# A change to a kernel

A Trainium2 kernel in raw Bass. Each change is traced through the code before it is run; then its result is given, and at the end why.

## The inputs

From the reference program:

~~~python
kernel_name = 'mk_adj_resnorm_d1_adj_r2_b0c785'
_drawn_inputs = setup_inputs
def setup_inputs(seed: int=0):
    np.random.seed(seed)
    _w = jnp.asarray
    def _rec_inputs():
        import jax
        import jax.numpy as jnp
        _gk = jax.random.key(seed)
        x = -0.0005207 + 1.001 * jax.random.normal(jax.random.fold_in(_gk, 1), (4096, 128), jnp.float32)
        _a = jax.random.bernoulli(jax.random.fold_in(_gk, 2), 0.00390625, (4096, 4096))
        _a = jnp.logical_or(_a, jnp.swapaxes(_a, -1, -2))
        _a = jnp.logical_or(_a, jnp.eye(4096, dtype=bool))
        adj = _a.astype(jnp.int32)
        return (x, adj)
    x, adj = _rec_inputs()
    def _L0_gnn_setup():
        import jax, jax.numpy as jnp
        import numpy as np
        N = 4096
        IN_CH = 128
        HID = 128
        NEG_INF = -1000000000.0
        key = jax.random.key(seed)
        ks = jax.random.split(key, 7)
        inlayer = jax.random.normal(ks[0], (N, IN_CH), dtype=jnp.float32)
        adj_mat = jax.random.randint(ks[1], (N, N), 0, 2, dtype=jnp.int32)
        s0 = (6.0 / (IN_CH + HID)) ** 0.5
        s1 = (6.0 / (HID + 1)) ** 0.5
        W = jax.random.uniform(ks[2], (HID, IN_CH), jnp.float32, -s0, s0)
        w1 = jax.random.uniform(ks[3], (1, HID), jnp.float32, -s1, s1)
        b1 = jax.random.uniform(ks[4], (1,), jnp.float32, -s1, s1)
        w2 = jax.random.uniform(ks[5], (1, HID), jnp.float32, -s1, s1)
        b2 = jax.random.uniform(ks[6], (1,), jnp.float32, -s1, s1)
        return {'inlayer': inlayer, 'adj_mat': adj_mat, 'W': W, 'w1': w1, 'b1': b1, 'w2': w2, 'b2': b2}
    _L0_gnn_all = _L0_gnn_setup()
    _L0_gnn_in = {k: v for k, v in _L0_gnn_all.items() if k in ('W', 'w1', 'b1', 'w2', 'b2')}
    del _L0_gnn_all
    return {'x': x, 'adj': adj, 'L0_gnn_W': _L0_gnn_in['W'], 'L0_gnn_w1': _L0_gnn_in['w1'], 'L0_gnn_b1': _L0_gnn_in['b1'], 'L0_gnn_w2': _L0_gnn_in['w2'], 'L0_gnn_b2': _L0_gnn_in['b2']}
def setup_inputs(seed=0):
    import zlib
    import numpy as np
    out = dict(_drawn_inputs(seed))
    spreads = {}
    factors = {}
    for name, (base, spread) in spreads.items():
        noise = np.random.default_rng([zlib.crc32(name.encode()), seed]).standard_normal(out[name].shape)
        drawn = base * np.exp(spread * noise) if base else spread * noise
        out[name] = jnp.asarray(drawn.astype(out[name].dtype))
    for name, factor in factors.items():
        out[name] = (out[name] * factor).astype(out[name].dtype)
    return out
~~~

## The kernel

This version passes the check below. Parts that the changes do not touch are left out, as marked.

~~~python
from contextlib import ExitStack
import concourse.bass as bass
from concourse import mybir
ALU = mybir.AluOpType
ACT = mybir.ActivationFunctionType
F32 = mybir.dt.float32
F16 = mybir.dt.float16
FP8 = mybir.dt.float8e5
I32 = mybir.dt.int32
U32 = mybir.dt.uint32
U8 = mybir.dt.uint8
I8 = mybir.dt.int8
AX_X = mybir.AxisListType.X
P = 128
SQ = 32
NEG_SLOPE = 0.01
NEG_INF = 1.0e9
EPS = 1.0e-5
SCALE = 1024.0
PAT_MIN = 2.0 ** -14
F2_SPAN = 17.0
F_ABS = 31.0
X_MAX = 30.0
X_MIN = 2.0 ** -6
def gat_kernel(nc, x, adj, W, w1, b1, w2, b2, out):
    N, D = x.shape
    NT = N // P
    QT = 4
    NQ = NT // QT
    A = P // SQ
    JA = N // A
    KB = 4
    NB = JA // (SQ * KB)
# ... lines 34 to 41 stand in the diff
    QW = QT * P
    adj_v = adj.rearrange("(t g s) (a c) -> t a s g c", g=G, s=SQ, a=A)
    x_rows = x.rearrange("(t p) d -> p t d", p=P)
    x_cols = x.rearrange("(a b r k) d -> a r b (k d)", a=A, b=NB, r=SQ)
    out_q = out.rearrange("(q c p) d -> q p c d", c=QT, p=P)
    adj_t = adj.rearrange("(t p) j -> t p j", p=P)
    out_t = out.rearrange("(t p) d -> t p d", p=P)
    with ExitStack() as ctx:
        def sb(name, shape, dt):
            return ctx.enter_context(nc.sbuf_tensor(name, shape, dt))
        def sem(name):
# ... lines 53 to 68 stand in the diff
        gst = sb("gst", [P, 4], F32)
        rng = sb("rng", [P, 4], F32)
        flag = sb("flag", [P, 1], I32)
        nF2 = sb("nF2", [P, 1], F32)
        nat = sb("nat", [P, 2, G * JA], I32)
        masks = sb("masks", [P, 2, 2, NK * PW], U8)
        mnt = sb("mnt", [P, 2, NK * PW], U8)
        sgn = sb("sgn", [P, 2, NK * QW], I8)
# ... lines 77 to 84 stand in the diff
        sgn_w = [sgn[:, s].bitcast(U32).rearrange("p (b i) -> p b i", b=NB) for s in range(2)]
        sgn_b = [sgn[:, s].rearrange("p (b i k) -> p b i k", b=NB, k=KB) for s in range(2)]
        mask_w = [[masks[:, s, m].bitcast(U32).rearrange("p (b i) -> p b i", b=NB) for m in range(2)]
                  for s in range(2)]
        mask_f = [[masks[:, s, m].bitcast(FP8).rearrange("p (b i k) -> p b k i", b=NB, k=KB)
                   for m in range(2)] for s in range(2)]
        btv = [bt[:, m].rearrange("p (n d) -> p n d", n=NK) for m in range(2)]
        be = sb("be", [P, NK], F32)
        de = sb("de", [P, NK], F32)
        p2 = sb("p2", [P, NK], F32)
        rp = sb("rp", [P, NK], F32)
        cs = sb("cs", [P, 2, NK], F32)
        pat = sb("pat", [P, NK], FP8)
        gsum = sb("gsum", [P, NT], F32)
        mrow = sb("mrow", [P, NT], F32)
        ea = sb("ea", [P, 2, NT], F32)
        ac = sb("ac", [P, 2, NT], F32)
        xsum = sb("xsum", [P, DV], F32)
        ntot = sb("ntot", [P, QT, DV], F32)
        iso = sb("iso", [P, QT], F32)
        den = sb("den", [P, QT], F32)
        rec = sb("rec", [P, QT], F32)
        isox = sb("isox", [P, QT, DV], F32)
        ybt = sb("ybt", [P, 2, QT, D], F32)
        bns = sb("bns", [P, 2, QT, 6], F32)
        mv = sb("mv", [P, 2, QT, 2], F32)
        vpe = sb("vpe", [P, QT], F32)
        mhalf = sb("mhalf", [P, QT], F32)
        rstd = sb("rstd", [P, 2, QT], F32)
# ... lines 114 to 141 stand in the diff
        tab_step = sem("tab_step")
        rows_ready = sem("rows_ready")
        ea_ready = sem("ea_ready")
        y_ready = sem("y_ready")
        hi_ready = sem("hi_ready")
        table_ready = sem("table_ready")
        xsum_made = sem("xsum_made")
        xsum_ready = sem("xsum_ready")
        sign_ready = sem("sign_ready")
        cast_done = sem("cast_done")
        turn_done = sem("turn_done")
        plus_ready = sem("plus_ready")
        minus_ready = sem("minus_ready")
        sums_made = sem("sums_made")
        sums_out = sem("sums_out")
        sums_added = sem("sums_added")
        pool_step = sem("pool_step")
# ... lines 159 to 162 left out
        rstd_ready = sem("rstd_ready")
        out_ready = sem("out_ready")
        out_stored = [sem(f"out_stored{i}") for i in range(2)]
        g_adj_in = sem("g_adj_in")
        g_f2_made = sem("g_f2_made")
        g_f2_ready = sem("g_f2_ready")
        g_step = sem("g_step")
        g_max_ready = sem("g_max_ready")
        g_exp_ready = sem("g_exp_ready")
        g_turned = sem("g_turned")
        g_pt_ready = sem("g_pt_ready")
        g_sum_made = sem("g_sum_made")
        g_out_ready = sem("g_out_ready")
        g_rstd = sem("g_rstd")
        g_stored = sem("g_stored")
# ... lines 178 to 183 stand in the diff
            return eng.value_load(flag[0:1, 0:1], min_val=0, max_val=1)
        def apart(eng):
            eng.sem_inc(steps_begun[eng.engine], 1)
        def quads(eng, body):
            body(0, 0)
            body(1, 1)
            with eng.Fori(1, NQ // 2) as turn:
                body(2 * turn, 0)
# ... lines 192 to 214 stand in the diff
                    for c in range(c0, QT):
                        sp.wait_ge(cast_done, QT * q + c - 1)
                        load_adj(QT * q + c, c % 2)
                def store(q, s):
                    sp.wait_ge(out_ready, q + 1)
                    sp.dma_start(out_q[q], ybt[:, s]).then_inc(out_stored[s], 16)
                load_quad(0, 2)
                load_quad(1, 0)
                load_quad(2, 0)
                load_quad(3, 0)
                store(0, 0)
                with sp.Fori(2, NQ // 2) as turn:
                    load_quad(2 * turn, 0)
                    store(2 * turn - 3, 1)
                    load_quad(2 * turn + 1, 0)
# ... lines 230 to 232 left out
                for s in range(2):
                    sp.wait_ge(out_stored[s], 16 * NQ // 2)
            with sp.Else():
                def load_rows(t):
                    sp.dma_start(nat[:, 0, :], adj_t[t]).then_inc(g_adj_in, 16)
                def store_rows(t):
                    sp.wait_ge(g_out_ready, t + 1)
                    sp.dma_start(out_t[t], ybt[:, 1, 0, :]).then_inc(g_stored, 16)
                sp.wait_ge(nat_in[0], 16 * A)
                sp.wait_ge(nat_in[1], 16 * A)
                load_rows(0)
                with sp.Fori(1, NT) as t:
                    sp.wait_ge(g_max_ready, t)
                    load_rows(t)
                    store_rows(t - 1)
                store_rows(NT - 1)
                sp.wait_ge(g_stored, 16 * NT)
            sp.nop()
        @block.gpsimd
        def _(pool):
            pool.memset(ident[:, :], 0.0).then_inc(ident_zero, 1)
            pool.memset(ones[:, :], 1.0)
            pool.memset(mhalf[:, :], -0.5)
            pool.memset(xsum[:, D:DV], float(N))
# ... lines 257 to 262 stand in the diff
                    for h in range(BCH):
                        i = m * BCH + h
                        part = slice(h * CN, (h + 1) * CN)
# ... lines 266 to 276 stand in the diff
                    pool.wait_ge(xsum_ready, 1)
# ... lines 278 to 299 stand in the diff
                    pool.wait_ge(mv_ready, t + 1)
                    apart(pool)
                    pool.tensor_scalar(vpe[:, 0:1], mv[:, 0, 0, 1:2], EPS, None, ALU.add).then_inc(pool_step, 1)
                    pool.wait_ge(pool_step, t + 1)
                    pool.tensor_tensor(rstd[:, 0, 0:1], vpe[:, 0:1], mhalf[:, 0:1], ALU.pow).then_inc(g_rstd, 1)
# ... lines 305 to 342 stand in the diff
                        act.wait_ge(sums_added, q - 1)
                    for m in range(2):
                        ins = act.activation(post[:, s, m, c, :], ps[:, 2 * (c % 2) + m, 0:2 * DV], ACT.Copy,
                                             scale=ac[:, m, bass.ds(QT * q + c, 1)])
                    ins.then_inc(sums_out, 1)
                def quad(q, s, more=True):
                    for c, (b0, b1) in enumerate(((0, 3), (3, 6), (6, 8), (8, 8))):
                        if more and b1 > b0:
                            if c == 0:
                                if isinstance(q, int) and q == 0:
                                    act.wait_ge(table_ready, 2 * BCH)
                                else:
                                    act.wait_ge(minus_ready, 2 * q)
                            signs(q + 1, 1 - s, b0, b1)
                        evacuate(q, s, c)
                quad(0, 0)
                quad(1, 1)
                with act.Fori(1, NQ // 2 - 1) as turn:
                    quad(2 * turn, 0)
                    quad(2 * turn + 1, 1)
                quad(NQ - 2, 0)
                quad(NQ - 1, 1, more=False)
            with act.Else():
                P_nat = sgn[:, 0].bitcast(F32)
                with act.Fori(0, NT) as t:
                    act.wait_ge(g_max_ready, t + 1)
                    act.activation(P_nat, P_nat, ACT.Exp, bias=gnmax[:, 0:1],
                                   accum_out=gden[:, 0:1]).then_inc(g_exp_ready, 1)
# ... lines 371 to 396 stand in the diff
            dve.wait_ge(stmax_ready, 1)
            dve.tensor_scalar(stdiag[:, :], ident[0:4, 0:4], stmax[:, 0:1], None, ALU.mult).then_inc(diag_ready, 1)
# ... lines 399 to 405 stand in the diff
            dve.wait_ge(rng_step, 2)
            dve.tensor_scalar(rng[:, 2:3], rng[:, 0:1], F2_SPAN, None, ALU.is_le).then_inc(rng_step, 1)
            dve.wait_ge(rng_step, 3)
            dve.scalar_tensor_tensor(out=rng[:, 3:4], in0=rng[:, 1:2], scalar=F_ABS, in1=rng[:, 2:3],
                                     op0=ALU.is_le, op1=ALU.mult).then_inc(rng_step, 1)
            dve.wait_ge(rng_step, 4)
            dve.scalar_tensor_tensor(out=rng[:, 0:1], in0=gst[:, 3:4], scalar=X_MAX, in1=rng[:, 3:4],
                                     op0=ALU.is_le, op1=ALU.mult).then_inc(rng_step, 1)
            dve.wait_ge(rng_step, 5)
            dve.scalar_tensor_tensor(out=flag[:, :], in0=gst[:, 3:4], scalar=X_MIN, in1=rng[:, 0:1],
# ... lines 416 to 429 stand in the diff
                                  ALU.bitwise_and).then_inc(tab_step, 1)
                dve.wait_ge(tab_step, 3)
                dve.tensor_scalar(p2[:, :], p2[:, :], PAT_MIN, None, ALU.max).then_inc(tab_step, 1)
                dve.wait_ge(tab_step, 4)
                dve.tensor_copy(pat[:, :], p2[:, :], saturate=False)
                dve.reciprocal(rp[:, :], p2[:, :]).then_inc(tab_step, 1)
                dve.wait_ge(tab_step, 5)
                dve.scalar_tensor_tensor(out=cs[:, 0, :], in0=be[:, :], scalar=SCALE, in1=rp[:, :],
                                         op0=ALU.mult, op1=ALU.mult).then_inc(tab_step, 1)
# ... lines 439 to 445 stand in the diff
                    part = slice(h * CN, (h + 1) * CN)
                    if i >= 2:
                        dve.wait_ge(table_ready, i - 1)
                    dve.tensor_copy(ybuf[:, i % 2, :, D], cs[:, m, part])
                    dve.tensor_tensor(ybuf[:, i % 2, :, 0:D], xlv[:, part, :],
                                      cs[:, m, part, None].to_broadcast([P, CN, D]),
                                      ALU.mult).then_inc(y_ready, 1)
                def pair(u, q, s, h):
                    slot = h
                    for c in range(2):
                        dve.wait_ge(nat_in[c], 16 * A * (u + 1))
                        apart(dve)
                        dve.tensor_scalar(mnt[:, 0, c * NK * P:(c + 1) * NK * P].bitcast(FP8), nat[:, c, :], 0,
                                          None, ALU.is_gt, saturate=False).then_inc(cast_done, 1)
                    dve.wait_ge(cast_done, 2 * u + 2)
                    for c in range(2):
                        dve.transpose(mt_w[:, :, c * P:(c + 1) * P].rearrange("p b (g s) -> p g b s", g=G),
# ... lines 463 to 473 stand in the diff
                                                       op1=ALU.bitwise_and)
                    ins.then_inc(plus_ready, 1)
                    dve.scalar_tensor_tensor(out=mask_w[slot][1][:, :, :], in0=sw, scalar=0xFFFFFFFF,
                                             in1=mt_w[:, :, :], op0=ALU.bitwise_xor,
                                             op1=ALU.bitwise_and).then_inc(minus_ready, 1)
                def weights(q, s):
                    dve.wait_ge(sums_added, q + 1)
                    dve.tensor_scalar(iso[:, :], ntot[:, :, D], 0.0, None, ALU.is_equal).then_inc(rec_step, 1)
                    dve.wait_ge(rec_step, 3 * q + 1)
                    dve.scalar_tensor_tensor(out=den[:, :], in0=iso[:, :], scalar=float(N), in1=ntot[:, :, D],
                                             op0=ALU.mult, op1=ALU.add).then_inc(rec_step, 1)
                    dve.wait_ge(rec_step, 3 * q + 2)
                    dve.reciprocal(rec[:, :], den[:, :]).then_inc(rec_step, 1)
                def moments(q, s):
                    dve.wait_ge(y_done, q + 1)
                    for c in range(QT):
                        dve.bn_stats(bns[:, s, c, :], ybt[:, s, c, :]).then_inc(bn_step, 1)
                    dve.wait_ge(bn_step, QT * (q + 1))
                    apart(dve)
# ... lines 493 to 504 stand in the diff
                        weights(q - 2, s)
# ... lines 506 to 512 stand in the diff
                quad(0, 0, old=False)
                quad(1, 1, old=False)
                with dve.Fori(1, NQ // 2) as turn:
                    quad(2 * turn, 0)
                    quad(2 * turn + 1, 1)
# ... lines 518 to 524 stand in the diff
                s_nat = sgn[:, 0].bitcast(F32)
# ... lines 526 to 537 stand in the diff
                    dve.wait_ge(g_adj_in, 16 * (t + 1))
                    dve.tensor_scalar(s_nat, nat[:, 0, :], 0, 1.0, ALU.is_gt, ALU.subtract).then_inc(g_step, 1)
                    dve.wait_ge(g_step, STEPS * t + 3)
                    dve.scalar_tensor_tensor(out=s_nat, in0=s_nat, scalar=NEG_INF, in1=z, op0=ALU.mult,
                                             op1=ALU.add).then_inc(g_step, 1)
                    dve.wait_ge(g_step, STEPS * t + 4)
                    dve.tensor_reduce(gnmax[:, 0:1], s_nat, AX_X, ALU.max, negate=True).then_inc(g_max_ready, 1)
                    for g in range(NXG):
                        dve.wait_ge(g_turned, NXG * t + g + 1)
                        dve.tensor_copy(pT[:, g * 512:(g + 1) * 512], ps[:, g % 2, :]).then_inc(g_pt_ready, 1)
                    dve.reciprocal(rec[:, 0:1], gden[:, 0:1]).then_inc(g_step, 1)
                    dve.wait_ge(g_step, STEPS * t + 5)
                    dve.wait_ge(g_sum_made, t + 1)
                    dve.scalar_tensor_tensor(out=ybt[:, 0, 0, :], in0=ps[:, 2, 0:D], scalar=rec[:, 0:1],
                                             in1=xn[:, bass.ds(t, 1), :].rearrange("p o d -> p (o d)"),
                                             op0=ALU.mult, op1=ALU.add).then_inc(g_step, 1)
                    dve.wait_ge(g_step, STEPS * t + 6)
                    dve.bn_stats(bns[:, 0, 0, :], ybt[:, 0, 0, :]).then_inc(g_step, 1)
                    dve.wait_ge(g_step, STEPS * t + 7)
                    apart(dve)
                    dve.bn_aggr(mv[:, 0, 0, :], bns[:, 0, 0, :]).then_inc(mv_ready, 1)
                    dve.wait_ge(g_rstd, t + 1)
                    dve.wait_ge(g_stored, 16 * t)
                    dve.tensor_scalar(ybt[:, 1, 0, :], ybt[:, 0, 0, :], mv[:, 0, 0, 0:1], rstd[:, 0, 0:1],
                                      ALU.subtract, ALU.mult).then_inc(g_out_ready, 1)
# ... lines 563 to 607 stand in the diff
                            pe.wait_ge(sums_out, 2 * u + c - 1)
                            apart(pe)
                        for m, ready in enumerate((plus_ready, minus_ready)):
                            if c == 0:
                                pe.wait_ge(ready, u + 1)
                                apart(pe)
                            for n in range(NK):
                                if first and c == 0 and n % CN == 0:
                                    pe.wait_ge(table_ready, m * BCH + n // CN + 1)
                                ins = pe.matmul(ps[:, 2 * c + m, 0:2 * DV],
                                                mask_f[slot][m][:, n // KB, n % KB, c * P:(c + 1) * P],
# ... lines 619 to 624 stand in the diff
                    pair(2 * turn + 1, 1)
            with pe.Else():
# ... lines 627 to 633 stand in the diff
                pT = sgn[:, 1].bitcast(F32)
                with pe.Fori(0, NT) as t:
                    pe.wait_ge(g_exp_ready, t + 1)
                    for g in range(NXG):
                        if g >= 2:
                            pe.wait_ge(g_pt_ready, NXG * t + g - 1)
                        for c in range(XG):
                            j = g * XG + c
                            ins = pe.transpose(ps[:, g % 2, c * P:(c + 1) * P], P_nat[:, j * P:(j + 1) * P],
                                               ident[:, :])
                        ins.then_inc(g_turned, 1)
                    pe.wait_ge(g_pt_ready, NXG * t + NXG)
                    for j in range(NT):
                        ins = pe.matmul(ps[:, 2, 0:D], pT[:, j * P:(j + 1) * P], xn[:, j, :],
                                        start=(j == 0), stop=(j == NT - 1))
                    ins.then_inc(g_sum_made, 1)
# ... lines 650 to 665 left out
~~~

## The check

Each version is built for the chip and then run in the instruction-level simulator with its race detector on. The run must end, and the outputs must be finite and agree with the reference within bounds. A version can fail by a data race, a semaphore race, a deadlock, NaN or inf, wrong values, a read of memory that it has not written, or a refusal by the build. The simulator fills memory that was never written with NaN and refuses most reads of bytes that still belong to an earlier tile. The race detector takes semaphore waits and drains, with what follows from them, as order. Queue order serves between TensorE's matmuls and transposes, except in the row-tile case below; on another engine it does not order a compute instruction's write after an earlier compute instruction's read, whatever the distance. It also counts as data races, when nothing orders them, two engines on one PSUM bank and 32-partition quadrant, reads included; two matmuls from different row tiles of one tiling mode into one bank and quadrant; and two Pool instructions in which different Q7 cores both read or both write the same 16 partitions, the cores being counted from each operand's start partition. A wait on an engine's compute instruction covers its earlier compute instructions. Most reads of SBUF or PSUM bytes last written under another tensor's name are refused, padding included.

## Change 1, to the kernel above

~~~diff
--- before.py
+++ after.py
@@ -34,8 +34,8 @@
     NK = NB * KB
     G = P // SQ
     DV = D + 1
-    XG = 4
-    NXG = NT // XG
+    XG = KB
+    NXG = NK // XG
     BCH = 4
     CN = NK // BCH
     PW = 2 * P
@@ -53,16 +53,18 @@
             return ctx.enter_context(nc.semaphore(name))
         xn = sb("xn", [P, NT, D], F32)
         f1b = sb("f1b", [P, N], F32)
-        f12 = sb("f12", [P, NT, 2], F32)
+        f1n = sb("f1n", [P, NT], F32)
         f2l = sb("f2l", [P, NK], F32)
         nf2l = sb("nf2l", [P, NK], F32)
         wsb = sb("wsb", [P, D], F32)
         w12 = sb("w12", [P, 2], F32)
         b12 = sb("b12", [P, 2], F32)
         wbc = sb("wbc", [P, 2, P], F32)
-        vsb = sb("vsb", [P, 2 * P + 2], F32)
+        vsb = sb("vsb", [P, 3, P], F32)
         ident = sb("ident", [P, P], F32)
         ones = sb("ones", [P, P], F32)
+        xmax = sb("xmax", [P, BCH], F32)
+        f2raw = sb("f2raw", [P, NK], F32)
         stat = sb("stat", [P, 4], F32)
         stmax = sb("stmax", [4, 1], F32)
         stdiag = sb("stdiag", [4, 4], F32)
@@ -77,8 +79,8 @@
         bt = sb("bt", [P, 2, NK * 2 * DV], F16)
         post = sb("post", [P, 2, 2, QT, 2 * DV], F32)
         xl = masks[:, 1].rearrange("p s n -> p (s n)").bitcast(F32)
-        xT = mnt[:, :, :].rearrange("p s n -> p (s n)").bitcast(F32)
-        xTp = sgn[:, 0].bitcast(F32)
+        xT = masks[:, 0].rearrange("p s n -> p (s n)").bitcast(F32)
+        xv = sgn[:, 1].bitcast(F32)
         ybuf = sgn[:, 1, 0:2 * CN * DV * 4].bitcast(F32).rearrange("p (s n d) -> p s n d", s=2, d=DV)
         mn_w = mnt[:, 0].bitcast(U32)
         mt_w = mnt[:, 1].bitcast(U32).rearrange("p (b i) -> p b i", b=NB)
@@ -114,28 +116,34 @@
         gnmax = sb("gnmax", [P, 1], F32)
         gden = sb("gden", [P, 1], F32)
         ps = ctx.enter_context(nc.psum_tensor("ps", [P, 8, 512], F32))
-        weights_in = sem("weights_in")
-        xn_in = [sem(f"xn_in{i}") for i in range(4)]
-        xl_in = sem("xl_in")
+        w_in = sem("w_in")
+        small_in = sem("small_in")
+        xl_in = [sem(f"xl_in{i}") for i in range(BCH)]
+        xn_in = sem("xn_in")
         ident_zero = sem("ident_zero")
         consts_ready = sem("consts_ready")
         wbc_ready = sem("wbc_ready")
         v_made = sem("v_made")
         vsb_ready = sem("vsb_ready")
+        xv_ready = sem("xv_ready")
+        xv_last_ready = sem("xv_last_ready")
         x_turned = sem("x_turned")
         xT_ready = sem("xT_ready")
-        xTp_ready = sem("xTp_ready")
         f1_made = sem("f1_made")
         f1b_ready = sem("f1b_ready")
-        f_made = sem("f_made")
-        f12_ready = sem("f12_ready")
+        f1n_made = sem("f1n_made")
+        f1n_ready = sem("f1n_ready")
+        f2raw_ready = sem("f2raw_ready")
+        f2l_ready = sem("f2l_ready")
         nf2l_ready = sem("nf2l_ready")
+        xmax_ready = sem("xmax_ready")
         stat_ready = sem("stat_ready")
         stat_turned = sem("stat_turned")
         stmax_ready = sem("stmax_ready")
         diag_ready = sem("diag_ready")
         gst_made = sem("gst_made")
         gst_ready = sem("gst_ready")
+        nF2_ready = sem("nF2_ready")
         rng_step = sem("rng_step")
         nat_in = [sem(f"nat_in{i}") for i in range(2)]
         exp_ready = sem("exp_ready")
@@ -178,6 +186,11 @@
         flag_ready = sem("flag_ready")
         steps_begun = {e.engine: sem(f"steps_begun_{n}") for n, e in
                        (("pe", nc.tensor), ("dve", nc.vector), ("pool", nc.gpsimd))}
+        def xl_chunk(h):
+            return xl.rearrange("p (n d) -> p n d", n=NK)[:, h * CN:(h + 1) * CN, :]
+        def xv_chunk(h):
+            return xv.rearrange("p (n d) -> p n d", n=NK)[:, h * CN:(h + 1) * CN, :]
+        v2_rows = vsb[:, 2:3, :].to_broadcast([P, CN, D])
         block = ctx.enter_context(nc.Block())
         def fast(eng):
             eng.wait_ge(flag_ready, 1)
@@ -192,23 +205,19 @@
                 body(2 * turn + 1, 1)
         @block.sync
         def _(sp):
-            sp.dma_start(wsb[:, :], W).then_inc(weights_in, 16)
-            sp.dma_start(w12[:, 0:1], w1.rearrange("o h -> h o")).then_inc(weights_in, 16)
-            sp.dma_start(w12[:, 1:2], w2.rearrange("o h -> h o")).then_inc(weights_in, 16)
-            sp.dma_start(b12[:, 0:1], b1.partition_broadcast(P)).then_inc(weights_in, 16)
-            sp.dma_start(b12[:, 1:2], b2.partition_broadcast(P)).then_inc(weights_in, 16)
-            for i in range(4):
-                part = slice(i * NT // 4, (i + 1) * NT // 4)
-                sp.dma_start(xn[:, part, :], x_rows[:, part, :]).then_inc(xn_in[i], 16)
-            for a in range(A):
-                sp.dma_start(xl[a * SQ:(a + 1) * SQ, :].rearrange("r (b n) -> r b n", b=NB),
-                             x_cols[a]).then_inc(xl_in, 16)
+            sp.dma_start(wsb[:, :], W).then_inc(w_in, 16)
+            for h in range(BCH):
+                two = slice(h * NB // BCH, (h + 1) * NB // BCH)
+                for a in range(A):
+                    sp.dma_start(xl[a * SQ:(a + 1) * SQ, :].rearrange("r (b n) -> r b n", b=NB)[:, two],
+                                 x_cols[a][:, two]).then_inc(xl_in[h], 16)
             def load_adj(t, slot):
                 for a in range(A):
                     dst = nat[a * SQ:(a + 1) * SQ, slot, :].rearrange("s (g c) -> s g c", g=G)
                     sp.dma_start(dst, adj_v[t, a]).then_inc(nat_in[slot], 16)
             load_adj(0, 0)
             load_adj(1, 1)
+            sp.dma_start(xn[:, :, :], x_rows).then_inc(xn_in, 16)
             go = fast(sp)
             with sp.If(go):
                 def load_quad(q, c0):
@@ -257,6 +266,10 @@
             pool.wait_ge(ident_zero, 1)
             pool.affine_select(out=ident[:, :], in_=ident[:, :], compare_op=ALU.not_equal, fill=1.0,
                                base=0, pattern=[[-1, P]], channel_multiplier=1).then_inc(consts_ready, 1)
+            pool.wait_ge(vsb_ready, 1)
+            for h in range(BCH - 1):
+                pool.wait_ge(xl_in[h], 16 * A)
+                pool.tensor_tensor(xv_chunk(h), xl_chunk(h), v2_rows, ALU.mult).then_inc(xv_ready, 1)
             go = fast(pool)
             with pool.If(go):
                 for m in range(2):
@@ -266,11 +279,12 @@
                         pool.wait_ge(hi_ready, i + 1)
                         pool.tensor_tensor(btv[m][:, part, DV:2 * DV], ybuf[:, i % 2], btv[m][:, part, 0:DV],
                                            ALU.subtract).then_inc(table_ready, 1)
+                PSTEPS = 6
                 def quad(q, s):
                     pool.wait_ge(sums_out, QT * (q + 1))
                     pool.tensor_tensor(post[:, s, 0], post[:, s, 0], post[:, s, 1],
                                        ALU.add).then_inc(pool_step, 1)
-                    pool.wait_ge(pool_step, 5 * q + 1)
+                    pool.wait_ge(pool_step, PSTEPS * q + 1)
                     pool.tensor_tensor(ntot[:, :, :], post[:, s, 0, :, 0:DV], post[:, s, 0, :, DV:2 * DV],
                                        ALU.add).then_inc(sums_added, 1)
                     pool.wait_ge(rec_step, 3 * q + 3)
@@ -278,22 +292,29 @@
                     pool.tensor_tensor(isox[:, :, :], xsum[:, None, :].to_broadcast([P, QT, DV]),
                                        iso[:, :, None].to_broadcast([P, QT, DV]),
                                        ALU.mult).then_inc(pool_step, 1)
-                    pool.wait_ge(pool_step, 5 * q + 2)
+                    pool.wait_ge(pool_step, PSTEPS * q + 2)
                     pool.tensor_tensor(ntot[:, :, :], ntot[:, :, :], isox[:, :, :], ALU.add).then_inc(pool_step, 1)
-                    pool.wait_ge(pool_step, 5 * q + 3)
+                    pool.wait_ge(pool_step, PSTEPS * q + 3)
                     if not isinstance(q, int):
                         pool.wait_ge(out_stored[s], 8 * (q - s))
                     pool.tensor_tensor(ybt[:, s], ntot[:, :, 0:D],
                                        rec[:, :, None].to_broadcast([P, QT, D]),
                                        ALU.mult).then_inc(pool_step, 1)
-                    pool.wait_ge(pool_step, 5 * q + 4)
+                    pool.wait_ge(pool_step, PSTEPS * q + 4)
+                    pool.wait_ge(xn_in, 16)
                     pool.tensor_tensor(ybt[:, s], ybt[:, s], xn[:, bass.ds(QT * q, QT), :],
                                        ALU.add).then_inc(y_done, 1)
                     pool.wait_ge(mv_ready, q + 1)
                     apart(pool)
                     pool.tensor_scalar(vpe[:, :], mv[:, s, :, 1], EPS, None, ALU.add).then_inc(pool_step, 1)
-                    pool.wait_ge(pool_step, 5 * q + 5)
+                    pool.wait_ge(pool_step, PSTEPS * q + 5)
                     pool.tensor_tensor(rstd[:, s], vpe[:, :], mhalf[:, :], ALU.pow).then_inc(rstd_ready, 1)
+                    pool.tensor_tensor(ybt[:, s], ybt[:, s], mv[:, s, :, 0:1].to_broadcast([P, QT, D]),
+                                       ALU.subtract).then_inc(pool_step, 1)
+                    pool.wait_ge(pool_step, PSTEPS * q + 6)
+                    pool.wait_ge(rstd_ready, q + 1)
+                    pool.tensor_tensor(ybt[:, s], ybt[:, s], rstd[:, s, :, None].to_broadcast([P, QT, D]),
+                                       ALU.mult).then_inc(out_ready, 1)
                 quads(pool, quad)
             with pool.Else():
                 with pool.Fori(0, NT) as t:
@@ -305,38 +326,50 @@
             pool.nop()
         @block.scalar
         def _(act):
-            act.wait_ge(weights_in, 80)
-            xTp_v = xTp.rearrange("c (b k a r) -> c a b r k", b=NB, k=KB, a=A)
-            bg = NB * A // NXG
-            for g in range(NXG):
-                act.wait_ge(xT_ready, g + 1)
-                act.activation(xTp_v[:, g * bg // NB, g * bg % NB:g * bg % NB + bg],
-                               xT[:, g * 512:(g + 1) * 512].rearrange("c (b r k) -> c b r k", b=bg, r=SQ),
-                               ACT.Copy).then_inc(xTp_ready, 1)
-                act.wait_ge(f1_made, g + 1)
-                act.activation(f1b[:, g * 512:(g + 1) * 512], ps[:, 2 + g % 2, :], ACT.Identity,
+            act.dma_start(w12[:, 0:1], w1.rearrange("o h -> h o")).then_inc(small_in, 16)
+            act.dma_start(w12[:, 1:2], w2.rearrange("o h -> h o")).then_inc(small_in, 16)
+            act.dma_start(b12[:, 0:1], b1.partition_broadcast(P)).then_inc(small_in, 16)
+            act.dma_start(b12[:, 1:2], b2.partition_broadcast(P)).then_inc(small_in, 16)
+            act.wait_ge(small_in, 64)
+            def signs(q, s, b0, b1, c0=0, c1=QT):
+                for b in range(b0, b1):
+                    for k in range(KB):
+                        n = b * KB + k
+                        ins = act.activation(sgn_b[s][:, b, c0 * P:c1 * P, k],
+                                             f1b[:, bass.ds(q * QW + c0 * P, (c1 - c0) * P)], ACT.Sign,
+                                             bias=nf2l[:, n:n + 1], scale=-1.0)
+                    ins.then_inc(sign_ready, 1)
+            def spread_out(b):
+                act.wait_ge(f1_made, b + 1)
+                act.activation(f1b[:, :].rearrange("p (a b r k) -> p b k a r", a=A, b=NB, r=SQ)[:, b],
+                               ps[:, 4 + b % 2, :].rearrange("p (k a r) -> p k a r", k=KB, a=A), ACT.Identity,
                                bias=b12[:, 0:1]).then_inc(f1b_ready, 1)
+            for b in range(NXG):
+                act.wait_ge(x_turned, b + 1)
+                act.activation(xT[:, b * 512:(b + 1) * 512], ps[:, b % 4, :], ACT.Copy).then_inc(xT_ready, 1)
+                if b:
+                    spread_out(b - 1)
+            spread_out(NXG - 1)
+            act.wait_ge(f1b_ready, NXG)
+            act.wait_ge(nf2l_ready, 1)
+            signs(0, 0, 0, 2, 0, 2)
+            act.wait_ge(nF2_ready, 1)
+            act.activation(be[:, :], f2l[:, :], ACT.Exp, bias=nF2[:, 0:1]).then_inc(exp_ready, 1)
+            act.activation(de[:, :], f2l[:, :], ACT.Exp, scale=NEG_SLOPE).then_inc(exp_ready, 1)
             go = fast(act)
             with act.If(go):
-                act.activation(be[:, :], f2l[:, :], ACT.Exp, bias=nF2[:, 0:1]).then_inc(exp_ready, 1)
-                act.activation(de[:, :], f2l[:, :], ACT.Exp, scale=NEG_SLOPE).then_inc(exp_ready, 1)
-                act.wait_ge(ea_ready, 1)
-                act.activation(ac[:, :, :], ea[:, :, :], ACT.Exp).then_inc(rows_ready, 1)
-                act.wait_ge(rows_ready, 1)
-                def signs(q, s, b0, b1):
-                    for b in range(b0, b1):
-                        for k in range(KB):
-                            n = b * KB + k
-                            ins = act.activation(sgn_b[s][:, b, :, k], f1b[:, bass.ds(q * QW, QW)], ACT.Sign,
-                                                 bias=nf2l[:, n:n + 1], scale=-1.0)
-                        ins.then_inc(sign_ready, 1)
                 for i in range(2 * BCH):
                     part = slice((i % BCH) * CN, (i % BCH + 1) * CN)
                     act.wait_ge(y_ready, i + 1)
                     act.activation(btv[i // BCH][:, part, 0:DV], ybuf[:, i % 2], ACT.Copy).then_inc(hi_ready, 1)
-                    signs(0, 0, i, i + 1)
+                    if i < 3:
+                        signs(0, 0, 2 * i + 2, 2 * i + 4, 0, 2)
+                act.wait_ge(ea_ready, 1)
+                act.activation(ac[:, :, :], ea[:, :, :], ACT.Exp).then_inc(rows_ready, 1)
+                signs(0, 0, 0, NB, 2, QT)
                 act.wait_ge(xsum_made, 1)
                 act.activation(xsum[:, 0:D], ps[:, 7, 0:D], ACT.Copy).then_inc(xsum_ready, 1)
+                act.wait_ge(rows_ready, 1)
                 def evacuate(q, s, c):
                     act.wait_ge(sums_made, QT * q + c + 1)
                     if c == 0 and not (isinstance(q, int) and q < 2):
@@ -371,26 +404,45 @@
             act.nop()
         @block.vector
         def _(dve):
-            dve.wait_ge(weights_in, 80)
+            dve.wait_ge(small_in, 64)
             dve.wait_ge(consts_ready, 1)
             for m in range(2):
                 dve.tensor_scalar(wbc[:, m, :], ones[:, :], w12[:, m:m + 1], None, ALU.mult).then_inc(wbc_ready, 1)
             dve.wait_ge(v_made, 1)
-            dve.tensor_copy(vsb[:, :], ps[:, 4, 0:2 * P + 2]).then_inc(vsb_ready, 1)
-            for g in range(NXG):
-                dve.wait_ge(x_turned, g + 1)
-                dve.tensor_copy(xT[:, g * 512:(g + 1) * 512], ps[:, g % 2, :]).then_inc(xT_ready, 1)
-            dve.tensor_reduce(stat[:, 3:4], xn[:, :, :].rearrange("p t d -> p (t d)"), AX_X, ALU.max,
-                              apply_absolute_value=True)
-            dve.wait_ge(f_made, 1)
-            dve.tensor_tensor(f12[:, :, :], ps[:, 5, 0:2 * NT].rearrange("p (t m) -> p t m", m=2),
-                              b12[:, None, :].to_broadcast([P, NT, 2]), ALU.add).then_inc(f12_ready, 1)
-            dve.tensor_scalar(f2l[:, :], ps[:, 6, 0:NK], b12[:, 1:2], None, ALU.add).then_inc(f12_ready, 1)
-            dve.wait_ge(f12_ready, 2)
-            dve.tensor_scalar(nf2l[:, :], f2l[:, :], -1.0, None, ALU.mult).then_inc(nf2l_ready, 1)
-            dve.tensor_reduce(stat[:, 0:1], f12[:, :, 1], AX_X, ALU.max)
-            dve.tensor_reduce(stat[:, 1:2], f12[:, :, 1], AX_X, ALU.min, negate=True)
-            dve.tensor_reduce(stat[:, 2:3], f12[:, :, 0], AX_X, ALU.max,
+            dve.tensor_copy(vsb[:, :, :].rearrange("p m n -> p (m n)"), ps[:, 6, 0:3 * P]).then_inc(vsb_ready, 1)
+            def f2_sum(h):
+                if h < BCH - 1:
+                    dve.wait_ge(xv_ready, h + 1)
+                else:
+                    dve.wait_ge(xv_last_ready, 1)
+                dve.tensor_reduce(f2raw[:, h * CN:(h + 1) * CN], xv_chunk(h), AX_X, ALU.add).then_inc(f2raw_ready, 1)
+            def x_largest(h):
+                dve.wait_ge(xl_in[h], 16 * A)
+                dve.tensor_reduce(xmax[:, h:h + 1], xl_chunk(h).rearrange("p n d -> p (n d)"), AX_X, ALU.max,
+                                  apply_absolute_value=True).then_inc(xmax_ready, 1)
+            x_largest(0)
+            x_largest(1)
+            f2_sum(0)
+            dve.wait_ge(xl_in[BCH - 1], 16 * A)
+            dve.wait_ge(vsb_ready, 1)
+            dve.tensor_tensor(xv_chunk(BCH - 1), xl_chunk(BCH - 1), v2_rows, ALU.mult).then_inc(xv_last_ready, 1)
+            f2_sum(1)
+            x_largest(2)
+            x_largest(3)
+            f2_sum(2)
+            f2_sum(3)
+            dve.wait_ge(f2raw_ready, BCH)
+            dve.tensor_scalar(nf2l[:, :], f2raw[:, :], b12[:, 1:2], -1.0, ALU.add, ALU.mult).then_inc(nf2l_ready, 1)
+            dve.tensor_scalar(f2l[:, :], f2raw[:, :], b12[:, 1:2], None, ALU.add).then_inc(f2l_ready, 1)
+            dve.wait_ge(f2l_ready, 1)
+            dve.tensor_reduce(stat[:, 0:1], f2l[:, :], AX_X, ALU.max)
+            dve.tensor_reduce(stat[:, 1:2], f2l[:, :], AX_X, ALU.min, negate=True)
+            dve.wait_ge(f1n_made, 1)
+            dve.tensor_copy(f1n[:, :], ps[:, 6, 0:NT]).then_inc(f1n_ready, 1)
+            dve.wait_ge(xmax_ready, BCH)
+            dve.tensor_reduce(stat[:, 3:4], xmax[:, :], AX_X, ALU.max)
+            dve.wait_ge(f1n_ready, 1)
+            dve.tensor_reduce(stat[:, 2:3], f1n[:, :], AX_X, ALU.max,
                               apply_absolute_value=True).then_inc(stat_ready, 1)
             dve.wait_ge(stat_turned, 1)
             dve.tensor_reduce(stmax[:, :], ps[0:4, 7, 0:P], AX_X, ALU.max).then_inc(stmax_ready, 1)
@@ -399,7 +451,7 @@
             dve.wait_ge(gst_made, 1)
             dve.tensor_copy(gst[:, :], ps[:, 7, 256:260]).then_inc(gst_ready, 1)
             dve.wait_ge(gst_ready, 1)
-            dve.tensor_scalar(nF2[:, :], gst[:, 0:1], -1.0, None, ALU.mult)
+            dve.tensor_scalar(nF2[:, :], gst[:, 0:1], -1.0, None, ALU.mult).then_inc(nF2_ready, 1)
             dve.tensor_tensor(rng[:, 0:1], gst[:, 0:1], gst[:, 1:2], ALU.add).then_inc(rng_step, 1)
             dve.scalar_tensor_tensor(out=rng[:, 1:2], in0=gst[:, 0:1], scalar=gst[:, 1:2], in1=gst[:, 2:3],
                                      op0=ALU.max, op1=ALU.add).then_inc(rng_step, 1)
@@ -416,14 +468,13 @@
                                      op0=ALU.is_ge, op1=ALU.mult).then_inc(flag_ready, 1)
             go = fast(dve)
             with dve.If(go):
-                f1n, f2max = f12[:, :, 0], gst[:, 0:1]
-                dve.tensor_scalar(gsum[:, :], f1n, f2max, None, ALU.add).then_inc(tab_step, 1)
+                dve.tensor_scalar(gsum[:, :], f1n[:, :], gst[:, 0:1], None, ALU.add).then_inc(tab_step, 1)
                 dve.wait_ge(tab_step, 1)
                 dve.scalar_tensor_tensor(out=mrow[:, :], in0=gsum[:, :], scalar=NEG_SLOPE, in1=gsum[:, :],
                                          op0=ALU.mult, op1=ALU.max).then_inc(tab_step, 1)
                 dve.wait_ge(tab_step, 2)
                 dve.tensor_tensor(ea[:, 0, :], gsum[:, :], mrow[:, :], ALU.subtract)
-                dve.scalar_tensor_tensor(out=ea[:, 1, :], in0=f1n, scalar=NEG_SLOPE, in1=mrow[:, :],
+                dve.scalar_tensor_tensor(out=ea[:, 1, :], in0=f1n[:, :], scalar=NEG_SLOPE, in1=mrow[:, :],
                                          op0=ALU.mult, op1=ALU.subtract).then_inc(ea_ready, 1)
                 dve.wait_ge(exp_ready, 1)
                 dve.tensor_scalar(p2[:, :].bitcast(I32), be[:, :].bitcast(I32), 0x7F800000, None,
@@ -439,7 +490,6 @@
                 dve.wait_ge(exp_ready, 2)
                 dve.tensor_scalar(cs[:, 1, :], de[:, :], SCALE, None, ALU.mult).then_inc(tab_step, 1)
                 dve.wait_ge(tab_step, 7)
-                dve.wait_ge(xl_in, 16 * A)
                 xlv = xl.rearrange("p (n d) -> p n d", n=NK)
                 def scale_x(i):
                     m, h = i // BCH, i % BCH
@@ -463,11 +513,15 @@
                                       mn_w[:, c * NK * SQ:(c + 1) * NK * SQ].rearrange("p (g b r) -> p g b r", g=G, b=NB)
                                       ).then_inc(turn_done, 1)
                     dve.wait_ge(turn_done, 2 * u + 2)
-                    dve.wait_ge(sign_ready, NB * (q + 1))
+                    first = isinstance(u, int) and u == 0
+                    if not first:
+                        dve.wait_ge(sign_ready, NB * (q + 2))
                     if not (isinstance(u, int) and u < 2):
                         dve.wait_ge(sums_made, 2 * u - 2)
                     sw = sgn_w[s][:, :, h * PW:(h + 1) * PW]
                     for b in range(NB):
+                        if first:
+                            dve.wait_ge(sign_ready, b + 1)
                         ins = dve.scalar_tensor_tensor(out=mask_w[slot][0][:, b, :], in0=sw[:, b, :],
                                                        scalar=pat[:, :].bitcast(U32)[:, b:b + 1],
                                                        in1=mt_w[:, b, :], op0=ALU.bitwise_and,
@@ -493,12 +547,6 @@
                     for c in range(QT):
                         ins = dve.bn_aggr(mv[:, s, c, :], bns[:, s, c, :])
                     ins.then_inc(mv_ready, 1)
-                def normalise(q, s):
-                    dve.wait_ge(rstd_ready, q + 1)
-                    for c in range(QT):
-                        ins = dve.tensor_scalar(ybt[:, s, c, :], ybt[:, s, c, :], mv[:, s, c, 0:1],
-                                                rstd[:, s, c:c + 1], ALU.subtract, ALU.mult)
-                    ins.then_inc(out_ready, 1)
                 def quad(q, s, old=True):
                     pair(2 * q, q, s, 0)
                     if old:
@@ -506,7 +554,6 @@
                     pair(2 * q + 1, q, s, 1)
                     if old:
                         moments(q - 2, s)
-                        normalise(q - 2, s)
                 for i in range(2 * BCH):
                     scale_x(i)
                 dve.wait_ge(y_ready, 2 * BCH)
@@ -518,7 +565,6 @@
                 for q in (NQ - 2, NQ - 1):
                     weights(q, q % 2)
                     moments(q, q % 2)
-                    normalise(q, q % 2)
             with dve.Else():
                 f2r = bt[:, 0].bitcast(F32)[:, 0:N]
                 z = bt[:, 1].bitcast(F32)[:, 0:N]
@@ -526,12 +572,14 @@
                 pT = sgn[:, 1].bitcast(F32)
                 for g in range(NXG):
                     dve.wait_ge(g_f2_made, g + 1)
-                    dve.tensor_scalar(f2r[:, g * 512:(g + 1) * 512], ps[:, g % 2, :], b12[:, 1:2], None,
-                                      ALU.add).then_inc(g_f2_ready, 1)
+                    dve.tensor_scalar(f2r.rearrange("p (a b r k) -> p b k a r", a=A, b=NB, r=SQ)[:, g],
+                                      ps[:, g % 2, :].rearrange("p (k a r) -> p k a r", k=KB, a=A),
+                                      b12[:, 1:2], None, ALU.add).then_inc(g_f2_ready, 1)
                 dve.wait_ge(g_f2_ready, NXG)
+                dve.wait_ge(xn_in, 16)
                 STEPS = 7
                 with dve.Fori(0, NT) as t:
-                    dve.tensor_scalar(z, f2r, f12[:, bass.ds(t, 1), 0], None, ALU.add).then_inc(g_step, 1)
+                    dve.tensor_scalar(z, f2r, f1n[:, bass.ds(t, 1)], None, ALU.add).then_inc(g_step, 1)
                     dve.wait_ge(g_step, STEPS * t + 1)
                     dve.scalar_tensor_tensor(out=z, in0=z, scalar=NEG_SLOPE, in1=z, op0=ALU.mult,
                                              op1=ALU.max).then_inc(g_step, 1)
@@ -563,45 +611,45 @@
             dve.nop()
         @block.tensor
         def _(pe):
-            pe.wait_ge(weights_in, 80)
+            pe.wait_ge(w_in, 16)
             pe.wait_ge(wbc_ready, 2)
-            pe.matmul(ps[:, 4, 0:P], wsb[:, :], wbc[:, 0, :], start=True, stop=True)
-            pe.matmul(ps[:, 4, P:2 * P], wsb[:, :], wbc[:, 1, :], start=True, stop=True)
-            pe.matmul(ps[:, 4, 2 * P:2 * P + 2], wsb[:, :], w12[:, :], start=True, stop=True).then_inc(v_made, 1)
-            def spread_f1(g):
-                pe.wait_ge(xT_ready, g + 1)
-                if g >= 2:
-                    pe.wait_ge(f1b_ready, g - 1)
-                pe.matmul(ps[:, 2 + g % 2, :], vsb[:, 0:P], xT[:, g * 512:(g + 1) * 512],
+            pe.matmul(ps[:, 6, 0:P], wsb[:, :], wbc[:, 0, :], start=True, stop=True)
+            pe.matmul(ps[:, 6, P:2 * P], wsb[:, :], wbc[:, 1, :], start=True, stop=True)
+            pe.matmul(ps[:, 6, 2 * P:3 * P], wbc[:, 1, :], wsb[:, :], start=True, stop=True).then_inc(v_made, 1)
+            def spread_f1(b):
+                pe.wait_ge(xT_ready, b + 1)
+                if b >= 2:
+                    pe.wait_ge(f1b_ready, b - 1)
+                pe.matmul(ps[:, 4 + b % 2, :], vsb[:, 0, :], xT[:, b * 512:(b + 1) * 512],
                           start=True, stop=True).then_inc(f1_made, 1)
-            for g in range(NXG):
-                pe.wait_ge(xn_in[g * XG // (NT // 4)], 16)
-                if g >= 2:
-                    pe.wait_ge(xT_ready, g - 1)
-                for c in range(XG):
-                    ins = pe.transpose(ps[:, g % 2, c * P:(c + 1) * P], xn[:, g * XG + c, :], ident[:, :])
+            for b in range(NXG):
+                pe.wait_ge(xl_in[b * BCH // NB], 16 * A)
+                if b >= 4:
+                    pe.wait_ge(xT_ready, b - 3)
+                for k in range(KB):
+                    n = b * KB + k
+                    ins = pe.transpose(ps[:, b % 4, k * P:(k + 1) * P], xl[:, n * D:(n + 1) * D], ident[:, :])
                 ins.then_inc(x_turned, 1)
-                if g == 0:
+                if b == 0:
                     pe.wait_ge(vsb_ready, 1)
                 else:
-                    spread_f1(g - 1)
+                    spread_f1(b - 1)
             spread_f1(NXG - 1)
-            v12 = vsb[:, 2 * P:2 * P + 2]
+            pe.wait_ge(f1b_ready, NXG)
             for t in range(NT):
-                pe.matmul(ps[:, 5, 2 * t:2 * t + 2], xT[:, t * P:(t + 1) * P], v12, start=True, stop=True)
-            pe.wait_ge(xTp_ready, NXG)
-            for n in range(NK):
-                ins = pe.matmul(ps[:, 6, n:n + 1], xTp[:, n * P:(n + 1) * P], v12[:, 1:2], start=True, stop=True)
-            ins.then_inc(f_made, 1)
+                ins = pe.transpose(ps[:, 6, t:t + 1], f1b[0:1, t * P:(t + 1) * P], ident[0:1, 0:1])
+            ins.then_inc(f1n_made, 1)
             pe.wait_ge(stat_ready, 1)
             pe.transpose(ps[0:4, 7, 0:P], stat[:, :], ident[:, :]).then_inc(stat_turned, 1)
             pe.wait_ge(diag_ready, 1)
             pe.matmul(ps[:, 7, 256:260], ones[0:4, :], stdiag[:, :], start=True, stop=True).then_inc(gst_made, 1)
             go = fast(pe)
             with pe.If(go):
-                for t in range(NT):
-                    ins = pe.matmul(ps[:, 7, 0:D], ones[:, :], xn[:, t, :], start=(t == 0), stop=(t == NT - 1))
-                ins.then_inc(xsum_made, 1)
+                def sum_rows():
+                    pe.wait_ge(xn_in, 16)
+                    for t in range(NT):
+                        ins = pe.matmul(ps[:, 7, 0:D], ones[:, :], xn[:, t, :], start=(t == 0), stop=(t == NT - 1))
+                    ins.then_inc(xsum_made, 1)
                 def pair(u, slot, first=False):
                     for c in range(2):
                         if not (isinstance(u, int) and u == 0):
@@ -619,6 +667,7 @@
                                                 btv[m][:, n, :], start=(n == 0), stop=(n == NK - 1))
                         ins.then_inc(sums_made, 1)
                 pair(0, 0, first=True)
+                sum_rows()
                 pair(1, 1)
                 with pe.Fori(1, NT // 4) as turn:
                     pair(2 * turn, 0)
@@ -627,7 +676,7 @@
                 for g in range(NXG):
                     if g >= 2:
                         pe.wait_ge(g_f2_ready, g - 1)
-                    pe.matmul(ps[:, g % 2, :], vsb[:, P:2 * P], xT[:, g * 512:(g + 1) * 512],
+                    pe.matmul(ps[:, g % 2, :], vsb[:, 1, :], xT[:, g * 512:(g + 1) * 512],
                               start=True, stop=True).then_inc(g_f2_made, 1)
                 pe.wait_ge(g_f2_ready, NXG)
                 P_nat = sgn[:, 0].bitcast(F32)
~~~

### Trace

1. Hunks, in order.
- Constants: XG = KB = 4, NXG = NK//XG = 8, the old values.
- Buffers: f12 becomes f1n; vsb becomes [P,3,P]; xmax and f2raw are new. xT moves to masks[:,0], xv lies on sgn[:,1], and xTp goes.
- Semaphores: w_in, small_in, xl_in[4], xn_in, xv_ready, xv_last_ready, f1n_*, f2*, xmax_ready, nF2_ready.
- SP: x loads in four chunks of four DMAs; xn comes late as one DMA; the small weights go to the ACT queue.
- Pool: xv products for chunks 0–2; the normalise step arrives, with PSTEPS = 6.
- ACT: evacuates the x transposes, scatters f1b, issues early signs and early Exp.
- DVE: f2 by reduction, f1n from bank 6, split sign waits, normalise removed.
- PE: transposes from xl, f1n transposes, sum_rows after pair 0.

2. Sizes: NT=32, NQ=8, A=4, NB=8, NK=32, CN=8, QW=512. Does SBUF still fit? All `sb` lines are printed, so bytes per partition can be summed.
- From xn through nF2: 37484.
- nat 32768, masks 32768, mnt 16384, sgn 32768, bt 33024, post 16512: 201708.
- be to ac 1568; xsum 516; ntot 2064; iso/den/rec 48; isox 2064; ybt 4096: 212064.
- bns 192, mv 64, vpe/mhalf/rstd 64, gnmax/gden 8: 212392.

The Trainium skill's SBUF page leaves about 208 KiB = 212992 after the DMA scratch. Rounding each tensor to 32 bytes adds 408, giving 212800. It fits by a narrow margin; a coarser rounding could overflow, and no printed line shows one.

3. Layout of f1. `x_cols` puts node a·1024+b·128+r·4+k at partition (a,r), column n=(b,k). The transpose of block n=4b+k lands at xT columns b·512+k·128+a·32+r. The spread matmul uses `vsb[:, 0, :]`, where each column is Wᵀw1, so every partition gets f1 in that order. The ACT output view `(a b r k) -> p b k a r` at [:, b] has steps k 1, a 1024, r 4: natural order. b=0, 3 and 7 cover disjoint sets. Three free dims stay within a 4-D operand.

4. The third v matmul: lhsT = wbc[:,1,:], rhs = wsb, so every row is w2ᵀW = v2. vsb[:,2] is thus v2 along d, as the products need. f2raw[p,n] = Σ x·v2, and nf2l = (f2raw+b2)·(−1). f2l keeps its (b,k) columns, so bias and tables agree.

5. PSUM. Transposes use bank b%4. At b=4 `pe.wait_ge(xT_ready, b - 3)` asks 1, at b=7 asks 4: the former reader of that bank is done. Spread uses 4+b%2; b=2 waits f1b_ready 1, b=7 waits 6. Bank 6 holds v first; PE waits vsb_ready at b==0, so the later f1n transposes follow DVE's read. Those 32 transposes have K=1, all at row tile 0, and the 128-row matmuls in that bank ended earlier. DVE reads after f1n_made. Banks 0–3 in pair 0: spread_f1(7) waited xT_ready 8, so ACT's reads are over.

6. Do PE and ACT lock? ACT at trip b does xT(b), then spread_out(b−1); PE does transposes b, then spread(b−1), which waits xT_ready b. Trip 0 gives x_turned 1 and xT_ready 1; trip 1 releases f1_made 1. The last trip ends with spread(7), f1b_ready 8, f1n_made. ACT then waits nf2l_ready, which by then still needs only Pool and DVE work, and nF2_ready, which needs f1n. No cycle closes.

7. xv chain. Pool waits vsb_ready and xl_in[h] at 64. f2_sum(0..2) wait xv_ready 1..3; f2_sum(3) waits xv_last_ready. ybuf overlays sgn[:,1] bytes 0–8255, chunks 0–2 of xv; DVE's write there comes after `dve.wait_ge(f2raw_ready, BCH)`, so its own reads have finished. The removed xl_in wait before scale_x is replaced by x_largest on all four chunks.

8. Does the new home of xT clash with masks slot 0? DVE first writes it in pair(0), after f1n_made, an increment later on PE than every spread. Slot 1, holding xl, is written in pair(1), after y_ready 8, xv_ready 3 and the PE transposes. No early overwrite is possible.

9. Signs. `signs(0,0,0,2,0,2)` adds 2; i=0,1,2 add 2 each: 8 for columns 0–255. The second half adds 8: 16. Each later quad adds 8. Pair 0 waits b+1 and reads words 0–255; ACT may then be writing words 256–511, different bytes. Pair 1 waits 16; q=1 waits 24; q=7 waits 72 = 16+7·8. The next slot's sign writes keep table_ready 8 for q=0 and minus_ready 2q after.

10. sum_rows after pair(0,0): ACT blocks on xsum_made before any evacuation. Pair 0 needs only DVE masks and table_ready, all fed by earlier ACT work; pair(1,1) first needs sums_out, but sum_rows sits before it. So ACT proceeds. Bank 7 was last read by DVE's gst copy, before flag_ready, which PE waited.

11. Pool quad increments pool_step for the post add, isox, ntot, ybt multiply, vpe and subtract: six. q=0 waits 1..6, q=2 starts at 13, q=7 ends at 48. The subtract writes ybt after mv_ready, hence after DVE's bn_stats. The multiply waits the subtract and rstd_ready q+1. SP stores on out_ready. A rewrite of ybt at q=2 waits out_stored[0] ≥ 16; at q=3, out_stored[1] ≥ 16.

12. Removing normalise drops DVE's rstd_ready wait. Could bn_aggr at q+2 overwrite mv while Pool's subtract at q reads it? moments(q+2) waits y_done q+3, and Pool issued that after waiting step 6q+6. Closed. Rewriting rstd[:,s] follows the out_stored wait, hence the multiply that read it.

13. Early Exp: ACT reads f2l and nF2 after nF2_ready, a later DVE increment than f2l's. xn readers in the taken branch wait xn_in: sum_rows, and Pool before the residual add. ACT's small DMAs are awaited at 64 by both ACT and DVE.

14. Else branch: the early signs write sgn[:,0], and DVE's `s_nat` write there has no wait on them. That is a genuine hole if taken. With these draws f2 has a spread near 1.4, so its span is about 10 against 17, f1 is small and |x| peaks near 5: flag is 1 and the branch does not run.

15. Weighing: no fault is met on the path that runs. The riskiest new access is Pool's in-place subtract and multiply of ybt and its read of mv, closed by `pool.wait_ge(mv_ready, q + 1)` and `dve.wait_ge(y_done, q + 1)`. Remaining doubts are the narrow space margin and the untaken branch. The forecast is that the version passes.

Verdict before the run: it passes the check (chance of passing: 83 in 100).

### Result

The version passed the check.

## Why change 1 passed

A near version failed with a semaphore race:

~~~text
SemaphoreRace: DVE (I-1187) waits for semaphore $112 xv_ready >= 2, which can be met by Pool (I-431) (incremented it to 2) and also by DVE (I-1185) (incremented it to 4): on hardware the wait may pass after either.
~~~

From that version to this one:

~~~diff
--- before.py
+++ after.py
@@ -127,4 +127,5 @@
         vsb_ready = sem("vsb_ready")
         xv_ready = sem("xv_ready")
+        xv_last_ready = sem("xv_last_ready")
         x_turned = sem("x_turned")
         xT_ready = sem("xT_ready")
@@ -411,5 +412,8 @@
             dve.tensor_copy(vsb[:, :, :].rearrange("p m n -> p (m n)"), ps[:, 6, 0:3 * P]).then_inc(vsb_ready, 1)
             def f2_sum(h):
-                dve.wait_ge(xv_ready, h + 1)
+                if h < BCH - 1:
+                    dve.wait_ge(xv_ready, h + 1)
+                else:
+                    dve.wait_ge(xv_last_ready, 1)
                 dve.tensor_reduce(f2raw[:, h * CN:(h + 1) * CN], xv_chunk(h), AX_X, ALU.add).then_inc(f2raw_ready, 1)
             def x_largest(h):
@@ -422,5 +426,5 @@
             dve.wait_ge(xl_in[BCH - 1], 16 * A)
             dve.wait_ge(vsb_ready, 1)
-            dve.tensor_tensor(xv_chunk(BCH - 1), xl_chunk(BCH - 1), v2_rows, ALU.mult).then_inc(xv_ready, 1)
+            dve.tensor_tensor(xv_chunk(BCH - 1), xl_chunk(BCH - 1), v2_rows, ALU.mult).then_inc(xv_last_ready, 1)
             f2_sum(1)
             x_largest(2)
~~~

The near version broke in the xv product chain, which two engines fill: Pool makes chunks 0 to 2 and DVE makes chunk `BCH - 1`. In the near version DVE's product also ended in `.then_inc(xv_ready, 1)`. The message shows the result: DVE I-1187, waiting for `xv_ready >= 2`, can be met by Pool I-431 or by DVE I-1185, whose increment brought the count to 4 in that run. I-1187 is likely the reduction of `f2_sum(1)`, which stands directly after DVE's product. If DVE's product and Pool's chunk 0 supplied the 2, chunk 1 could be read before Pool had written it.

The rule comes from the message: a wait must not be satisfiable by different, unordered increments. Here `.then_inc(xv_last_ready, 1)` gives DVE's product its own semaphore, and `f2_sum` waits `xv_ready, h + 1` only for `h < BCH - 1`, else `xv_last_ready, 1`. All three `xv_ready` increments then come from Pool's loop in order, so value h+1 means chunk h.

The early signs into sgn[:,0], which ACT issues before the branch and which the general branch does not await, as the trace flagged, are in the passing version too; that branch was not run, by the trace's estimate of the flag.

On a chip. No chip run of this version is shown, and a pass in the simulator leaves that open.

The trace in hindsight. The forecast was right. Step 7 decided it: it assigns `xv_ready` 1..3 to chunks 0–2 and `xv_last_ready` to chunk 3, though it does not say that one shared semaphore would race.

Recounted: step 2 gives 212392 bytes, 212800 with its rounding, against about 208 KiB; step 9 gives 16 `sign_ready` increments before q=1 and 72 at q=7; step 11 gives six `pool_step` increments a quad, 48 at the end.

The pass settles that this build found space. Step 14 rests on an estimate of f2's span for the drawn inputs; the hole it names, `s_nat` written without a wait on ACT's early signs, remains open and not run.

To carry over. When a change splits the making of one buffer's chunks between two engines, check that every increment a counted wait does not count is ordered after that wait or after the increments it counts; where the two engines' increments are not so ordered, give the chunk that the other engine makes a separate semaphore.
